# A change to a kernel

A Trainium2 kernel in Tile. Each change is traced through the code before it is run; then its result is given, and at the end why.

## The inputs

From the reference program:

~~~python
kernel_name = 'mk_conv_attn_hybrid_d2_conv_nchw384_bd3b13'
~~~

The reference program's inputs, by name, type and shape:

~~~text
x: float32 [8, 384, 32, 32]
L0_conv_norm_w: float32 [384]
L0_conv_in_proj_w: float32 [768, 384]
L0_conv_conv1d_w: float32 [384, 4]
L0_conv_conv1d_b: float32 [384]
L0_conv_x_proj_w: float32 [56, 384]
L0_conv_dt_proj_w: float32 [384, 24]
L0_conv_dt_proj_b: float32 [384]
L0_conv_A_log: float32 [384, 16]
L0_conv_D_param: float32 [384]
L0_conv_out_proj_w: float32 [384, 384]
L0_conv_scale_mod: float32 [1]
L0_conv_dw_w: float32 [384, 3, 3]
L0_conv_dw_b: float32 [384]
L0_conv_res_scale: float32 [1]
L1_attn_Wq: float32 [384, 384]
L1_attn_bq: float32 [384]
L1_attn_Wk: float32 [384, 384]
L1_attn_bk: float32 [384]
L1_attn_Wv: float32 [384, 384]
L1_attn_bv: float32 [384]
L1_attn_Wo: float32 [384, 384]
L1_attn_bo: float32 [384]
L1_ffn_c_fc_1: float32 [1536, 32]
L1_ffn_c_fc_2: float32 [1, 12]
L1_ffn_c_proj_1: float32 [32, 1536]
L1_ffn_c_proj_2: float32 [12, 1]
~~~

## The kernel

This version passes the check below. Parts that the changes do not touch are left out, as marked.

~~~python
from contextlib import ExitStack
import concourse.bass as bass
import concourse.tile as tile
from concourse import mybir
from concourse._compat import with_exitstack
from concourse.masks import make_causal_mask, make_identity
F32 = mybir.dt.float32
BF16 = mybir.dt.bfloat16
AF = mybir.ActivationFunctionType
ALU = mybir.AluOpType
AX = mybir.AxisListType
PSUM = bass.MemoryType.PSUM
DRAM = bass.MemoryType.DRAM
P = 128
B, C, H, W = 8, 384, 32, 32
L = H * W
CT = C // P
HALF = 512
NH = L // HALF
RH = HALF // W
NS = 16
# ... lines 22 to 27 stand in the diff
FT = FF // P
KI, KO = 32, 12
RG = P // KI
COLS = {}
_n = 0
for _name, _w in (
    ("norm_w", 1), ("conv1d_b", 1), ("dt_b", 1), ("D", 1), ("dw_b", 1),
    ("bq", 1), ("bk", 1), ("bo", 1), ("fc2", 1),
    ("conv1d_w", 4), ("dw_w", 9), ("A_log", NS),
):
    COLS[_name] = (_n, _w)
    _n += _w
NCOL = _n
@with_exitstack
def conv_attn_hybrid_kernel(
    ctx: ExitStack,
    tc: tile.TileContext,
    x: bass.AP,
    chan: bass.AP,
    in_wT: bass.AP,
    xp_wT: bass.AP,
    dt_wT: bass.AP,
    out_wT: bass.AP,
    scale_mod: bass.AP,
    res_scale: bass.AP,
    Wq: bass.AP,
    Wk: bass.AP,
    Wv: bass.AP,
    bv: bass.AP,
    Wo: bass.AP,
    fc1T: bass.AP,
    proj1T: bass.AP,
    proj2: bass.AP,
    out: bass.AP,
):
    nc = tc.nc
    const = ctx.enter_context(tc.tile_pool(name="const", bufs=1))
    dram = ctx.enter_context(tc.tile_pool(name="dram", bufs=1, space=DRAM))
    ident = const.tile([P, P], F32, name="ident")
    make_identity(nc, ident)
    ones = const.tile([P, P], F32, name="ones")
    nc.gpsimd.memset(ones, 1.0)
    eps6 = const.tile([P, 1], F32, name="eps6")
    nc.gpsimd.memset(eps6, 1e-6)
    eps5 = const.tile([P, 1], F32, name="eps5")
    nc.gpsimd.memset(eps5, 1e-5)
    cv = const.tile([P, CT, NCOL], F32, name="cv")
    nc.sync.dma_start(cv, chan.rearrange("(c p) k -> p c k", p=P))
    def col(name, c, k=0):
        i = COLS[name][0] + k
        return cv[:, c, i : i + 1]
    x1d = [dram.tile([C, L], F32, name=f"x1d_{b}", tag=f"x1d_{b}") for b in range(B)]
    def mm(out_, lhsT, rhs, first, last):
        nc.tensor.matmul(out_, lhsT=lhsT, rhs=rhs, start=first, stop=last)
    def rsqrt_mean(dst, ssum, eps):
        nc.scalar.activation(dst, ssum, AF.Ln, bias=eps, scale=1.0 / C)
# ... lines 84 to 95 stand in the diff
        w_xp = w0.tile([P, CT, P], F32, name="w_xp")
        nc.gpsimd.memset(w_xp, 0.0)
        xp_w = xp_wT.rearrange("(c p) e -> p c e", p=P)
        for c in range(CT):
            nc.sync.dma_start(w_xp[:, :, c * KI : c * KI + RANK], xp_w[:, :, 0:RANK])
        nc.sync.dma_start(w_xp[:, :, CT * KI : P], xp_w[:, :, RANK:XD])
        w_dt = w0.tile([P, P], F32, name="w_dt")
        for c in range(CT):
            nc.sync.dma_start(w_dt[c * KI : c * KI + RANK, :], dt_wT[:, c * P : (c + 1) * P])
        w_out = w0.tile([P, CT, C], F32, name="w_out")
        nc.sync.dma_start(w_out, out_wT.rearrange("(c p) e -> p c e", p=P))
        res = w0.tile([P, 1], F32, name="res")
        nc.sync.dma_start(res, res_scale.partition_broadcast(P))
        rsm = w0.tile([P, 1], F32, name="rsm")
        nc.sync.dma_start(rsm, scale_mod.partition_broadcast(P))
# ... lines 111 to 116 stand in the diff
            for j in range(GJ):
                nc.sync.dma_start(
                    nA[e * NS : (e + 1) * NS, :].rearrange("n (a j) -> n a j", j=GJ)[:, :, j],
                    chan.rearrange("(a e j) k -> e j k a", e=GC, j=GJ)[e, j, a0 : a0 + NS, :],
# ... lines 121 to 134 stand in the diff
        nc.gpsimd.memset(one, 1.0)
        for base, sign in ((0, 1), (NS - 1, -1)):
            nc.gpsimd.affine_select(
                one, one, pattern=[[-sign * NS, GC]], compare_op=ALU.is_ge, fill=0.0, base=base,
                channel_multiplier=sign,
# ... lines 140 to 416 stand in the diff
    sm = ctx.enter_context(tc.tile_pool(name="sm", bufs=6))
    psp_ = ctx.enter_context(tc.tile_pool(name="psp", bufs=3, space=PSUM))
    psc_ = ctx.enter_context(tc.tile_pool(name="psc", bufs=2, space=PSUM))
    wts = {}
    for name, src in (("q", Wq), ("k", Wk), ("v", Wv), ("o", Wo)):
        wts[name] = w1.tile([P, CT, C], F32, name=f"w_{name}")
        nc.sync.dma_start(wts[name], src.rearrange("(c p) e -> p c e", p=P))
    bvb = w1.tile([P, C], F32, name="bvb")
    nc.sync.dma_start(bvb, bv.partition_broadcast(P))
    w_fc1 = w1.tile([P, FT // RG, P], F32, name="w_fc1")
    for r in range(RG):
        nc.sync.dma_start(
            w_fc1[r * KI : (r + 1) * KI], fc1T.rearrange("i (a r e) -> r i a e", r=RG, e=P)[r]
        )
    w_p1 = w1.tile([P, FT, KI], F32, name="w_p1")
    nc.sync.dma_start(w_p1, proj1T.rearrange("(f p) i -> p f i", p=P))
    neg = w1.tile([P, P], F32, name="neg")
    make_causal_mask(nc, neg, mask_val=-1e30)
    kr1 = w1.tile([P, CT, RG, KI], F32, name="kr1")
    for c in range(CT):
        nc.vector.tensor_scalar_mul(kr1[:, c], ones.rearrange("p (r i) -> p r i", i=KI), col("fc2", c))
        for base, sign in ((c * P, 1), (KO - 1 - c * P, -1)):
            nc.gpsimd.affine_select(
                kr1[:, c], kr1[:, c], pattern=[[0, RG], [-sign * KO, KI]], compare_op=ALU.is_ge, fill=0.0,
                base=base, channel_multiplier=sign,
            )
    kr2 = w1.tile([P, C], F32, name="kr2")
    nc.sync.dma_start(kr2, proj2.partition_broadcast(P))
    for r in range(RG):
        k2 = kr2[r * KI : (r + 1) * KI]
        for base, sign in ((0, 1), (KO - 1, -1)):
            nc.gpsimd.affine_select(
                k2, k2, pattern=[[sign, C]], compare_op=ALU.is_ge, fill=0.0, base=base,
                channel_multiplier=-sign * KO,
            )
    def pair(name):
        return psp_.tile([P, 2, HALF], F32, tag="s", name=name)
    def wide(name):
        return pair(name).rearrange("p a t -> p (a t)")
    def halves():
        return [slice(hf * HALF, (hf + 1) * HALF) for hf in range(NH)]
    def layernorm(dst, src, n):
        pm = wide(f"pm_{n}")
        for hs in halves():
            for c in range(CT):
                mm(pm[:, hs], ones, src[:, c, hs], c == 0, c == CT - 1)
        for c in range(CT):
            nc.vector.scalar_tensor_tensor(dst[:, c, :], pm, -1.0 / C, src[:, c, :], ALU.mult, ALU.add)
        pv = wide(f"pv_{n}")
        sqs = []
        for c in range(CT):
            sq = att.tile([P, L], F32, tag="w4k", name=f"lsq_{n}_{c}", bufs=5)
            nc.scalar.activation(sq, dst[:, c, :], AF.Square)
            sqs.append(sq)
        for hs in halves():
            for c in range(CT):
                mm(pv[:, hs], ones, sqs[c][:, hs], c == 0, c == CT - 1)
        rs = att.tile([P, L], F32, tag="w4k", name=f"lrs_{n}", bufs=5)
        rsqrt_mean(rs, pv, eps5)
        for c in range(CT):
            nc.gpsimd.tensor_mul(dst[:, c, :], dst[:, c, :], rs)
    def start(b):
        x1 = tok.tile([P, CT, L], F32, tag="x1", name=f"x1_{b}")
        nc.sync.dma_start(x1, x1d[b].rearrange("(c p) t -> p c t", p=P))
        xn = tok.tile([P, CT, L], F32, tag="xn", name=f"xn_{b}")
        layernorm(xn, x1, f"a{b}")
        qT = tok.tile([P, CT, L], F32, tag="qT", name=f"qT_{b}", bufs=1)
        kT = tok.tile([P, CT, L], F32, tag="kT", name=f"kT_{b}", bufs=1)
        v = tok.tile([P, L // P, C], F32, tag="v", name=f"v_{b}", bufs=1)
        for m in range(CT):
            for w, dst in (("q", qT), ("k", kT)):
                pq = wide(f"p{w}_{b}_{m}")
                for hs in halves():
                    for c in range(CT):
                        mm(pq[:, hs], wts[w][:, c, m * P : (m + 1) * P], xn[:, c, hs], c == 0, c == CT - 1)
                if w == "q":
                    nc.vector.tensor_scalar(
                        dst[:, m, :], pq, col("bq", m), HD**-0.5, ALU.add, ALU.mult
                    )
                else:
                    nc.scalar.activation(dst[:, m, :], pq, AF.Identity, bias=col("bk", m))
        for t in range(L // P):
            pv = psc_.tile([P, HALF], F32, tag="c", name=f"pvv_{b}_{t}")
            for c in range(CT):
                mm(pv[:, 0:C], xn[:, c, t * P : (t + 1) * P], wts["v"][:, c, :], c == 0, c == CT - 1)
            nc.vector.tensor_add(v[:, t, :], pv[:, 0:C], bvb)
        return x1, qT, kT, v
    def attend(b, hp, hf, qT, kT, v, cT):
        pc = psc_.tile([P, HALF], F32, tag="c", name=f"pc_{b}_{hp}_{hf}")
        nq = HALF // P
        n = f"{b}_{hp}_{hf}"
        top, bottom = slice(0, HD), slice(HD, P)
        pT = att.tile([P, 2, (hf + 1) * nq, nq, P], F32, tag=f"pT{hf}", name=f"pT_{n}", bufs=1)
        for qi in range(nq):
            i = hf * nq + qi
            nk = (i + 1) * P
            segs = [(k0, min(nk, k0 + HALF)) for k0 in range(0, nk, HALF)]
            ss = []
            nmax = sm.tile([P, 2, 2], F32, tag="nmax", name=f"nmax_{n}_{qi}")
            for g, (k0, k1) in enumerate(segs):
                s = pair(f"s_{n}_{qi}_{g}")
                ss.append(s)
                diag = k1 == nk
                for hh, r in enumerate((top, bottom)):
                    mm(s[:, hh, 0 : k1 - k0], qT[r, hp, i * P : nk], kT[r, hp, k0:k1], True, not diag)
                if diag:
                    for hh in range(2):
                        mm(s[:, hh, i * P - k0 : k1 - k0], ident, neg, False, True)
                nc.vector.tensor_reduce(nmax[:, g, :], s[:, :, 0 : k1 - k0], AX.X, ALU.max, negate=True)
# ... lines 526 to 528 left out
            p = att.tile([P, 2, L], F32, tag="w8k", name=f"p_{n}_{qi}", bufs=2)
            for hh in range(2):
                for g, (k0, k1) in enumerate(segs):
                    nc.scalar.activation(
                        p[:, hh, k0:k1], ss[g][:, hh, 0 : k1 - k0], AF.Exp, bias=nmax[:, 0, hh : hh + 1],
# ... lines 534 to 538 left out
            for hh in range(2):
                nc.gpsimd.tensor_scalar(
                    p[:, hh, 0:nk], p[:, hh, 0:nk], den[:, 0, hh : hh + 1], 1.0, ALU.mult, ALU.mult
                )
                for j0 in range(0, i + 1, 4):
                    j1 = min(i + 1, j0 + 4)
                    t = psc_.tile([P, 4, P], F32, tag="c", name=f"t_{n}_{hh}_{qi}_{j0}")
                    for j in range(j0, j1):
                        nc.tensor.transpose(t[:, j - j0, :], p[:, hh, j * P : (j + 1) * P], ident)
                    if j0 == 0:
                        nc.vector.tensor_copy(pT[:, hh, j0:j1, qi, :], t[:, 0 : j1 - j0, :])
                    else:
                        nc.scalar.copy(pT[:, hh, j0:j1, qi, :], t[:, 0 : j1 - j0, :])
        nj = (hf + 1) * nq
        for j in range(nj):
            q0 = max(0, j - hf * nq)
            for hh, r in enumerate((top, bottom)):
                head = 2 * hp + hh
                mm(
                    pc[r, q0 * P : HALF],
# ... lines 559 to 563 left out
        nc.scalar.copy(cT[:, hp, hf * HALF : (hf + 1) * HALF], pc)
    def project(b, x1, cT):
        for m in range(CT):
            po = wide(f"po_{b}_{m}")
            for hs in halves():
                for c in range(CT):
                    mm(po[:, hs], wts["o"][:, c, m * P : (m + 1) * P], cT[:, c, hs], c == 0, c == CT - 1)
            nc.vector.scalar_tensor_tensor(x1[:, m, :], po, col("bo", m), x1[:, m, :], ALU.add, ALU.add)
    def feed_forward(b, x1):
        xn = tok.tile([P, CT, L], F32, tag="xn", name=f"xn2_{b}")
        layernorm(xn, x1, f"f{b}")
        y = att.tile([P, L], F32, tag="y", name=f"y_{b}", bufs=1)
        py = wide(f"pyf_{b}")
        for hs in halves():
            for c in range(CT):
                mm(py[:, hs], kr1[:, c].rearrange("p r i -> p (r i)"), xn[:, c, hs], c == 0, c == CT - 1)
        nc.vector.tensor_copy(y, py)
        z = att.tile([P, L], F32, tag="y2", name=f"zf_{b}", bufs=1)
        for hf, hs in enumerate(halves()):
            pz = psc_.tile([P, HALF], F32, tag="c", name=f"pzf_{b}_{hf}")
            for a in range(FT // RG):
                for r0 in range(0, RG, 2):
                    ph = pair(f"ph_{b}_{hf}_{a}_{r0}")
                    for r in (r0, r0 + 1):
                        rows_ = slice(r * KI, (r + 1) * KI)
                        mm(ph[:, r - r0, :], w_fc1[rows_, a, :], y[rows_, hs], True, True)
                    g = att.tile([P, 2, HALF], F32, tag="w4k", name=f"g_{b}_{hf}_{a}_{r0}", bufs=5)
                    nc.scalar.activation(g, ph, AF.Gelu)
                    for r in (r0, r0 + 1):
                        mm(
                            pz[r * KI : (r + 1) * KI, :], w_p1[:, a * RG + r, :], g[:, r - r0, :], a == 0,
                            a == FT // RG - 1,
                        )
            nc.vector.tensor_copy(z[:, hs], pz)
        ob = out[b].rearrange("(c p) h w -> c p (h w)", p=P)
        for m in range(CT):
            pe = wide(f"pe_{b}_{m}")
            for hs in halves():
                mm(pe[:, hs], kr2[:, m * P : (m + 1) * P], z[:, hs], True, True)
            nc.vector.tensor_add(x1[:, m, :], pe, x1[:, m, :])
            nc.sync.dma_start(ob[m], x1[:, m, :])
    for b in range(B):
        x1, qT, kT, v = start(b)
        cT = tok.tile([P, CT, L], F32, tag="xn", name=f"cT_{b}")
        for hp in range(HEADS // 2):
            for hf in range(NH):
# ... lines 610 to 612 left out
def _layout(i):
    import numpy as np
    g = {k: np.asarray(a) for k, a in i.items()}
    l0, at, ff = "L0_conv_", "L1_attn_", "L1_ffn_"
    cols = {
        "norm_w": g[l0 + "norm_w"],
        "conv1d_b": g[l0 + "conv1d_b"],
        "dt_b": g[l0 + "dt_proj_b"],
        "D": g[l0 + "D_param"],
        "dw_b": g[l0 + "dw_b"],
        "bq": g[at + "bq"],
        "bk": g[at + "bk"],
        "bo": g[at + "bo"],
        "fc2": np.tile(g[ff + "c_fc_2"].reshape(-1), KI),
        "conv1d_w": g[l0 + "conv1d_w"],
        "dw_w": g[l0 + "dw_w"].reshape(C, 9),
        "A_log": g[l0 + "A_log"],
    }
    chan = np.concatenate([cols[k].reshape(C, w) for k, (_, w) in COLS.items()], axis=1)
    return {
        "x": g["x"],
        "chan": chan,
# ... lines 635 to 640 left out
        "Wq": g[at + "Wq"],
        "Wk": g[at + "Wk"],
        "Wv": g[at + "Wv"],
# ... lines 644 to 649 left out
_OUT = ((B, C, H, W), "float32")
def kernel(**inputs):
# ... lines 652 to 655 left out
    arrays, args = {}, []
    for name, a in _layout(inputs).items():
        a = np.ascontiguousarray(a)
        arrays[f"in_{name}"] = a
        args.append(nc.dram_tensor(f"in_{name}", a.shape, mybir.dt.from_np(a.dtype), kind="ExternalInput").ap())
    args.append(nc.dram_tensor("out_0", _OUT[0], mybir.dt.from_np(np.dtype(_OUT[1])), kind="ExternalOutput").ap())
# ... lines 662 to 665 left out
~~~

## The check

Each version is built for the chip and then run in the instruction-level simulator with its race detector on. The run must end, and the outputs must be finite and agree with the reference within bounds. A version can fail by a data race, a semaphore race, a deadlock, NaN or inf, wrong values, a read of memory that it has not written, or a refusal by the build. The simulator fills memory that was never written with NaN and refuses most reads of bytes that still belong to an earlier tile. Tile gives a tile its slot at its first write; tiles of one tag take their slots in the order in which the code first writes them, while other ready work may be reordered; a deadlock over slots is found when the kernel is built.

## Change 1, to the kernel above

~~~diff
--- before.py
+++ after.py
@@ -22,6 +22,9 @@
 RANK = 24
 GC = P // NS
 GJ = 4
+TAPS = 4
+WP = W + 2
+PADDED = (H + 2) * WP
 XD = RANK + 2 * NS
 HEADS, HD = 6, 64
 FF = 1536
@@ -84,12 +87,11 @@
         nc.scalar.activation(dst, dst, AF.Exp, scale=-0.5)
     with ExitStack() as s0:
         w0 = s0.enter_context(tc.tile_pool(name="w0", bufs=1))
-        big = s0.enter_context(tc.tile_pool(name="big", bufs=1))
-        tmp = s0.enter_context(tc.tile_pool(name="tmp", bufs=4))
-        scan = s0.enter_context(tc.tile_pool(name="scan", bufs=2))
+        bg = s0.enter_context(tc.tile_pool(name="bg", bufs=2))
+        scan = s0.enter_context(tc.tile_pool(name="scan", bufs=1))
         dsc = s0.enter_context(tc.tile_pool(name="dsc", bufs=1, space=DRAM))
-        psm = s0.enter_context(tc.tile_pool(name="psm", bufs=2, space=PSUM))
-        psd = s0.enter_context(tc.tile_pool(name="psd", bufs=2, space=PSUM))
+        psm = s0.enter_context(tc.tile_pool(name="psm", bufs=3, space=PSUM))
+        psb = s0.enter_context(tc.tile_pool(name="psb", bufs=3, space=PSUM))
         psy = s0.enter_context(tc.tile_pool(name="psy", bufs=1, space=PSUM))
         w_in = w0.tile([P, CT, 2 * C], F32, name="w_in")
         nc.sync.dma_start(w_in, in_wT.rearrange("(c p) e -> p c e", p=P))
@@ -111,6 +113,9 @@
         nc.vector.tensor_mul(rsm, rsm, res)
         hres = w0.tile([P, 1], F32, name="hres")
         nc.vector.tensor_scalar_mul(hres, res, 0.5)
+        hdw = w0.tile([P, CT, 1], F32, name="hdw")
+        i0 = COLS["dw_b"][0]
+        nc.vector.tensor_scalar_mul(hdw, cv[:, :, i0 : i0 + 1], 0.5)
         a0 = COLS["A_log"][0]
         nA = w0.tile([P, C // GC], F32, name="nA")
         for e in range(GC):
@@ -121,14 +126,10 @@
                 )
         nc.scalar.activation(nA, nA, AF.Exp)
         nc.vector.tensor_scalar_mul(nA, nA, -1.0)
-        dup32 = w0.tile([P, GC, NS], F32, name="dup32")
+        dup8 = w0.tile([P, GC, 1], F32, name="dup8")
         dup = w0.tile([P, P], BF16, name="dup")
-        nc.vector.tensor_reduce(
-            dup32[:, :, 0], ident.rearrange("p (a e) -> p e a", e=GC), AX.X, ALU.max
-        )
-        nc.vector.tensor_copy(
-            dup.rearrange("p (e n) -> p e n", n=NS), dup32[:, :, 0:1].to_broadcast([P, GC, NS])
-        )
+        nc.vector.tensor_reduce(dup8[:, :, 0], ident.rearrange("p (a e) -> p e a", e=GC), AX.X, ALU.max)
+        nc.vector.tensor_copy(dup.rearrange("p (e n) -> p e n", n=NS), dup8.to_broadcast([P, GC, NS]))
         sel = w0.tile([P, GJ, GC, GJ], F32, name="sel")
         nc.gpsimd.memset(sel, 0.0)
         one = w0.tile([P, GC], F32, name="one")
@@ -140,277 +141,405 @@
             )
         for j in range(GJ):
             nc.vector.tensor_copy(sel[:, j, :, j], one)
-        dg1 = w0.tile([P, CT, 4, P], F32, name="dg1")
-        dg2 = w0.tile([P, CT, 9, P], F32, name="dg2")
-        for c in range(CT):
-            for k in range(4):
-                nc.vector.tensor_scalar_mul(dg1[:, c, k, :], ident, col("conv1d_w", c, k))
-            for k in range(9):
-                nc.gpsimd.tensor_scalar_mul(dg2[:, c, k, :], ident, col("dw_w", c, k))
-        def d32(name):
-            return [dsc.tile([C, L], F32, name=f"{name}_{b}", tag=f"{name}_{b}") for b in range(B)]
-        dud = d32("dud")
+        eye32 = w0.tile([P, KI], F32, name="eye32")
+        nc.vector.tensor_reduce(eye32, ident.rearrange("p (a m) -> p m a", m=KI), AX.X, ALU.max)
+        NG = C // KI
+        wc = []
+        for d in range(2):
+            tap = w0.tile([P, NG], F32, name=f"tap_{d}")
+            for k in range(TAPS):
+                i = COLS["conv1d_w"][0] + (TAPS - 1 - k if d else k)
+                nc.sync.dma_start(tap[k * KI : (k + 1) * KI, :], chan.rearrange("(g p) k -> k p g", p=KI)[i])
+            w = w0.tile([P, NG, KI], F32, name=f"wc_{d}")
+            nc.vector.tensor_mul(
+                w, eye32.unsqueeze(1).to_broadcast([P, NG, KI]), tap.unsqueeze(2).to_broadcast([P, NG, KI])
+            )
+            wc.append(w)
+        R3 = 3 * KI
+        tap2 = w0.tile([P, 3, NG], F32, name="tap2")
+        for dx in range(3):
+            for dy in range(3):
+                i = COLS["dw_w"][0] + dy * 3 + dx
+                nc.sync.dma_start(
+                    tap2[dx * KI : (dx + 1) * KI, dy, :], chan.rearrange("(g p) k -> k p g", p=KI)[i]
+                )
+        wd = w0.tile([P, 3, NG, KI], F32, name="wd")
+        for dy in range(3):
+            nc.vector.tensor_mul(
+                wd[0:R3, dy], eye32[0:R3].unsqueeze(1).to_broadcast([R3, NG, KI]),
+                tap2[0:R3, dy, :].unsqueeze(2).to_broadcast([R3, NG, KI]),
+            )
+        def d32(name, n=B):
+            return [dsc.tile([C, L], F32, name=f"{name}_{b}", tag=f"{name}_{b}") for b in range(n)]
+        usd = d32("usd")
         zd = d32("zd")
         based = d32("based")
         ygd = d32("ygd")
+        urd = [dsc.tile([C, L + 6], F32, name=f"urd_{b}", tag=f"urd_{b}") for b in range(2)]
+        xpd = [dsc.tile([C, PADDED], F32, name=f"xpd_{b}", tag=f"xpd_{b}") for b in range(2)]
         ded = [[dsc.tile([C, L], F32, name=f"ded_{b}_{d}", tag=f"ded_{b}_{d}") for d in range(2)] for b in range(B)]
         dusd = [
             [dsc.tile([3, C, L], BF16, name=f"dusd_{b}_{d}", tag=f"dusd_{b}_{d}") for d in range(2)]
             for b in range(B)
         ]
         bcd = [[dsc.tile([2 * NS, L], F32, name=f"bcd_{b}_{d}", tag=f"bcd_{b}_{d}") for d in range(2)] for b in range(B)]
-        def t2k(name):
-            return tmp.tile([P, HALF], F32, tag="t2k", name=name)
-        def t6k(name, dt=F32):
-            return tmp.tile([P, CT, HALF], dt, tag="t6k", name=name, bufs=7)
+        zero = w0.tile([P, CT, 3], F32, name="zero")
+        nc.gpsimd.memset(zero, 0.0)
+        for i in range(2):
+            for o in (0, L + 3):
+                nc.sync.dma_start(
+                    urd[i].rearrange("(c p) t -> p c t", p=P)[:, :, o : o + 3], zero
+                )
+        def t4(name):
+            return bg.tile([P, L], F32, tag="t4", name=name, bufs=12)
         def ps(name):
             return psm.tile([P, HALF], F32, tag="m", name=name)
-        def halfof(t, hf):
-            return t.rearrange("(c p) t -> p c t", p=P)[:, :, hf * HALF : (hf + 1) * HALF]
-        def rows(t, c, hf, dy=0, dx=0):
-            return t[:, c, 1 + hf * RH + dy : 1 + hf * RH + dy + RH, 1 + dx : 1 + dx + W]
         def grid(t):
             return t.rearrange("p (r w) -> p r w", w=W)
+        def half(hf):
+            return slice(hf * HALF, (hf + 1) * HALF)
+        def chans(c):
+            return slice(c * P, (c + 1) * P)
+        def inside(t, c, hf):
+            return t[:, c].rearrange("p (h w) -> p h w", w=WP)[:, 1 + hf * RH : 1 + (hf + 1) * RH, 1 : 1 + W]
+        class Later:
+            def __init__(self):
+                self.at, self.queue = 0, []
+            def put(self, *args):
+                self.queue.append((self.at + 2, args))
+            def step(self):
+                self.at += 1
+                while self.queue and self.queue[0][0] <= self.at:
+                    nc.sync.dma_start(*self.queue.pop(0)[1])
+            def flush(self):
+                while self.queue:
+                    nc.sync.dma_start(*self.queue.pop(0)[1])
+        later = Later()
         def inputs(b):
-            xp = big.tile([P, CT, H + 2, W + 2], F32, tag="xp", name=f"xp_{b}")
-            ur = big.tile([P, CT, L + 6], F32, tag="ur", name=f"ur_{b}")
-            nc.gpsimd.memset(xp[:, :, 0 : H + 2 : H + 1, :], 0.0)
-            nc.gpsimd.memset(xp[:, :, 1 : H + 1, 0 : W + 2 : W + 1], 0.0)
-            nc.gpsimd.memset(ur[:, :, 0:3], 0.0)
-            nc.gpsimd.memset(ur[:, :, L + 3 : L + 6], 0.0)
-            xb = x[b].rearrange("(c p) h w -> p c (h w)", p=P)
+            xp = bg.tile([P, CT, PADDED], F32, tag="x14", name=f"xp_{b}", bufs=1)
+            xg = xp.rearrange("p c (h w) -> p c h w", w=WP)
+            xt, sq = [], []
+            for c in range(CT):
+                t = t4(f"xt_{b}_{c}")
+                nc.sync.dma_start(t, x[b, chans(c)].rearrange("p h w -> p (h w)"))
+                xt.append(t)
+            nc.gpsimd.memset(xg[:, :, 0 : H + 2 : H + 1, :], 0.0)
+            nc.gpsimd.memset(xg[:, :, 1 : H + 1, 0 : W + 2 : W + 1], 0.0)
+            yield 3
+            for c in range(CT):
+                t = t4(f"sq_{b}_{c}")
+                nc.scalar.activation(t, xt[c], AF.Square)
+                sq.append(t)
+                yield 1
+            pss = []
             for hf in range(NH):
-                xt = t6k(f"xt_{b}_{hf}")
-                nc.sync.dma_start(xt, xb[:, :, hf * HALF : (hf + 1) * HALF])
-                pss = ps(f"pss_{b}_{hf}")
+                t = ps(f"pss_{b}_{hf}")
                 for c in range(CT):
-                    sq = t2k(f"sq_{b}_{hf}_{c}")
-                    nc.scalar.activation(sq, xt[:, c, :], AF.Square)
-                    mm(pss, ones, sq, c == 0, c == CT - 1)
-                yield
-                rs = t2k(f"rs_{b}_{hf}")
-                rsqrt_mean(rs, pss, eps6)
+                    mm(t, ones, sq[c][:, half(hf)], c == 0, c == CT - 1)
+                pss.append(t)
+                yield 2.6
+            for t in pss:
+                rsqrt_mean(t, t, eps6)
+            yield 2
+            for hf in range(NH):
                 for c in range(CT):
                     nc.vector.scalar_tensor_tensor(
-                        rows(xp, c, hf), grid(xt[:, c, :]), col("norm_w", c), grid(rs),
+                        inside(xp, c, hf), grid(xt[c][:, half(hf)]), col("norm_w", c), grid(pss[hf]),
                         ALU.mult, ALU.mult,
                     )
-                yield
-                for m in range(CT):
-                    pu = ps(f"pu_{b}_{hf}_{m}")
+                yield 2
+            for c in range(CT):
+                later.put(xpd[b % 2][chans(c)], xp[:, c])
+            for m in range(CT):
+                ut = t4(f"ut_{b}_{m}")
+                for hf in range(NH):
+                    pu = ps(f"pu_{b}_{m}_{hf}")
                     for c in range(CT):
-                        mm(grid(pu), w_in[:, c, m * P : (m + 1) * P], rows(xp, c, hf), c == 0, c == CT - 1)
-                    nc.scalar.copy(ur[:, m, 3 + hf * HALF : 3 + (hf + 1) * HALF], pu)
-                    yield
-            du_ = big.tile([P, CT, L], F32, tag="du", name=f"du_{b}")
+                        mm(grid(pu), w_in[:, c, chans(m)], inside(xp, c, hf), c == 0, c == CT - 1)
+                    nc.scalar.copy(ut[:, half(hf)], pu)
+                    yield 2.6
+                later.put(urd[b % 2][chans(m), 3 : 3 + L], ut)
+            zs = []
+            for m in range(CT):
+                z = t4(f"z_{b}_{m}")
+                for hf in range(NH):
+                    pz = ps(f"pz_{b}_{m}_{hf}")
+                    for c in range(CT):
+                        mm(grid(pz), w_in[:, c, C + m * P : C + (m + 1) * P], inside(xp, c, hf), c == 0, c == CT - 1)
+                    nc.scalar.copy(z[:, half(hf)], pz)
+                    yield 2.6
+                zs.append(z)
+            later.flush()
+            us = [[t4(f"u_{b}_{d}_{c}") for c in range(CT)] for d in range(2)]
+            HT = HALF + 3
+            for c in range(CT):
+                for hf in range(NH):
+                    ct = bg.tile([P, GJ, HT], F32, tag="t8", name=f"ct_{b}_{c}_{hf}")
+                    src = urd[b % 2][chans(c)].rearrange("(g p) t -> p g t", p=KI)
+                    for k in range(TAPS):
+                        o = hf * HALF + k
+                        nc.sync.dma_start(ct[k * KI : (k + 1) * KI], src[:, :, o : o + HT])
+                    if c == 0 and hf == 0:
+                        for z in zs:
+                            nc.scalar.activation(z, z, AF.Silu)
+                        for m in range(CT):
+                            later.put(zd[b][chans(m)], zs[m])
+                        yield 5
+                    for d in range(2):
+                        pc = ps(f"pc_{b}_{c}_{hf}_{d}")
+                        for g in range(RG):
+                            mm(
+                                pc[g * KI : (g + 1) * KI, :], wc[d][:, c * RG + g, :],
+                                ct[:, g, 3 * d : 3 * d + HALF], True, True,
+                            )
+                        nc.scalar.activation(us[d][c][:, half(hf)], pc, AF.Identity, bias=col("conv1d_b", c))
+                        yield 1
             for d in range(2):
+                for c in range(CT):
+                    nc.scalar.activation(us[d][c], us[d][c], AF.Silu)
+            yield 7
+            yield from local(b, xp)
+            for d in range(2):
+                yield from steps_of(b, d, us)
+        def local(b, xp):
+            HW = (RH + 2) * WP
+            for c in range(CT):
+                xr = t4(f"xr_{b}_{c}")
+                nc.sync.dma_start(xr, x[b, chans(c)].rearrange("p h w -> p (h w)"))
                 for hf in range(NH):
-                    yield from unit(b, d, hf, ur, du_)
-            yield from gate_and_local(b, xp)
-        n_inputs = 10 + 32 + 30
-        def unit(b, d, hf, ur, du_):
-            n = f"{b}_{d}_{hf}"
-            hs = slice(hf * HALF, (hf + 1) * HALF)
-            u = t6k(f"u_{n}")
-            for c in range(CT):
-                pc = ps(f"pc_{n}_{c}")
-                for k in range(4):
-                    o = hf * HALF + (k if d == 0 else 6 - k)
-                    mm(pc, dg1[:, c, k, :], ur[:, c, o : o + HALF], k == 0, k == 3)
-                nc.scalar.activation(u[:, c, :], pc, AF.Identity, bias=col("conv1d_b", c))
-                yield
-            nc.scalar.activation(u, u, AF.Silu)
-            px = ps(f"px_{n}")
-            for c in range(CT):
-                mm(px, w_xp[:, c, :], u[:, c, :], c == 0, c == CT - 1)
-            xd = tmp.tile([P, HALF], F32, tag="xd", name=f"xd_{n}", bufs=2)
-            nc.scalar.copy(xd, px)
-            nc.sync.dma_start(bcd[b][d][:, hs], xd[CT * KI : P, :])
-            yield
-            e, de = t6k(f"e_{n}"), t6k(f"de_{n}")
-            for c in range(CT):
-                pd = ps(f"pd_{n}_{c}")
-                r = slice(c * KI, c * KI + RANK)
-                mm(pd, w_dt[r, :], xd[r, :], True, True)
-                nc.scalar.activation(e[:, c, :], pd, AF.Abs, bias=col("dt_b", c))
-                nc.scalar.activation(de[:, c, :], pd, AF.Relu, bias=col("dt_b", c))
-            yield
-            nc.scalar.activation(e, e, AF.Exp, scale=-1.0)
-            ln = t6k(f"ln_{n}")
-            nc.scalar.activation(ln, e, AF.Ln, bias=ones[:, 0:1])
-            cor = t6k(f"cor_{n}")
-            nc.vector.tensor_scalar(cor, e, 1.0, 1.0, ALU.add, ALU.subtract)
-            nc.gpsimd.tensor_sub(cor, e, cor)
-            nc.gpsimd.tensor_add(de, de, cor)
-            yield
-            nc.gpsimd.tensor_add(de, de, ln)
-            for r in range(RG):
-                nc.sync.dma_start(
-                    ded[b][d].rearrange("(c a r) t -> r a c t", a=KI, r=RG)[r, :, :, hs], de[r * KI : (r + 1) * KI]
-                )
-            nc.gpsimd.tensor_mul(de, de, u)
-            for c in range(CT):
-                if d == 0:
-                    nc.scalar.mul(du_[:, c, hs], u[:, c, :], col("D", c))
-                else:
+                    dt_ = bg.tile([P, GJ, HW], F32, tag="t10", name=f"dt_{b}_{c}_{hf}")
+                    src = xpd[b % 2][chans(c)].rearrange("(g p) t -> p g t", p=KI)
+                    for dx in range(3):
+                        o = hf * RH * WP + dx
+                        nc.sync.dma_start(dt_[dx * KI : (dx + 1) * KI, :, 0 : HW - 2], src[:, :, o : o + HW - 2])
+                    yield 0.5
+                    pw = ps(f"pw_{b}_{c}_{hf}")
+                    for dy in range(3):
+                        for g in range(RG):
+                            rhs = dt_[0:R3, g, dy * WP : (dy + RH) * WP].rearrange("p (r w) -> p r w", w=WP)
+                            mm(
+                                grid(pw[g * KI : (g + 1) * KI, :]), wd[0:R3, dy, c * RG + g, :], rhs[:, :, 0:W],
+                                dy == 0, dy == 2,
+                            )
+                    nc.scalar.activation(pw, pw, AF.Tanh, scale=0.5, bias=hdw[:, c, :])
+                    yield 2.6
                     nc.vector.scalar_tensor_tensor(
-                        du_[:, c, hs], u[:, c, :], col("D", c), du_[:, c, hs], ALU.mult, ALU.add
-                    )
-            if d == 1:
-                nc.sync.dma_start(halfof(dud[b], hf), du_[:, :, hs])
-            yield
-            for k in range(3):
-                part = t6k(f"part_{n}_{k}", BF16)
-                if k < 2:
-                    nc.scalar.copy(part, de)
-                    nc.gpsimd.tensor_sub(de, de, part)
-                else:
-                    nc.scalar.copy(part, de)
-                nc.sync.dma_start(halfof(dusd[b][d][k], hf), part)
-            yield
-        def gate_and_local(b, xp):
-            zs, lfs = [], []
-            for hf in range(NH):
-                z = t6k(f"z_{b}_{hf}")
-                for m in range(CT):
-                    pz = ps(f"pz_{b}_{hf}_{m}")
-                    for c in range(CT):
-                        mm(grid(pz), w_in[:, c, C + m * P : C + (m + 1) * P], rows(xp, c, hf), c == 0, c == CT - 1)
-                    nc.scalar.copy(z[:, m, :], pz)
-                    yield
-                zs.append(z)
-            for hf in range(NH):
-                lf = t6k(f"lf_{b}_{hf}")
-                for m in range(CT):
-                    pw = ps(f"pw_{b}_{hf}_{m}")
-                    for k in range(9):
-                        mm(grid(pw), dg2[:, m, k, :], rows(xp, m, hf, k // 3 - 1, k % 3 - 1), k == 0, k == 8)
-                        if k % 3 == 2:
-                            yield
-                    nc.scalar.activation(lf[:, m, :], pw, AF.Identity, bias=col("dw_b", m))
-                lfs.append(lf)
-            for hf in range(NH):
-                nc.scalar.activation(zs[hf], zs[hf], AF.Silu)
-                nc.sync.dma_start(halfof(zd[b], hf), zs[hf])
-                nc.scalar.activation(lfs[hf], lfs[hf], AF.Tanh, scale=0.5)
-            for hf in range(NH):
-                lf = lfs[hf]
-                for m in range(CT):
-                    xr = t2k(f"xr_{b}_{hf}_{m}")
-                    nc.sync.dma_start(
-                        xr, x[b, m * P : (m + 1) * P].rearrange("p h w -> p (h w)")[:, hf * HALF : (hf + 1) * HALF]
+                        grid(pw), grid(pw), 1.0, inside(xp, c, hf), ALU.add, ALU.mult
                     )
                     nc.vector.scalar_tensor_tensor(
-                        grid(lf[:, m, :]), grid(lf[:, m, :]), 1.0, rows(xp, m, hf), ALU.add, ALU.mult
+                        xr[:, half(hf)], pw, hres, xr[:, half(hf)], ALU.mult, ALU.add
                     )
-                    nc.vector.scalar_tensor_tensor(xr, lf[:, m, :], hres, xr, ALU.mult, ALU.add)
-                    nc.sync.dma_start(based[b][m * P : (m + 1) * P, hf * HALF : (hf + 1) * HALF], xr)
-                    yield
-        def scans(b, step):
-            bc = []
-            for d in range(2):
-                t = scan.tile([P, 2, L], F32, tag=f"bc{d}", name=f"bc_{b}_{d}", bufs=1)
-                for k in range(2):
-                    nc.sync.dma_start(
-                        t[:, k, :], bcd[b][d][k * NS : (k + 1) * NS, :].unsqueeze(0).to_broadcast([GC, NS, L])
+                    yield 1.3
+                later.put(based[b][chans(c)], xr)
+        def steps_of(b, d, us):
+            xd = t4(f"xd_{b}_{d}")
+            for hf in range(NH):
+                px = ps(f"px_{b}_{d}_{hf}")
+                for c in range(CT):
+                    mm(px, w_xp[:, c, :], us[d][c][:, half(hf)], c == 0, c == CT - 1)
+                nc.scalar.copy(xd[:, half(hf)], px)
+                yield 2.6
+            later.put(bcd[b][d], xd[CT * KI : P, :])
+            if d == 0:
+                for c in range(CT):
+                    t = t4(f"us_{b}_{c}")
+                    nc.gpsimd.tensor_add(t, us[0][c], us[1][c])
+                    later.put(usd[b][chans(c)], t)
+                    yield 2.3
+            for c in range(CT):
+                n = f"{b}_{d}_{c}"
+                e, de = t4(f"e_{n}"), t4(f"de_{n}")
+                r = slice(c * KI, c * KI + RANK)
+                for hf in range(NH):
+                    pd = ps(f"pd_{n}_{hf}")
+                    mm(pd, w_dt[r, :], xd[r, half(hf)], True, True)
+                    nc.scalar.activation(e[:, half(hf)], pd, AF.Abs, bias=col("dt_b", c))
+                    nc.scalar.activation(de[:, half(hf)], pd, AF.Relu, bias=col("dt_b", c))
+                    yield 1.4
+                nc.scalar.activation(e, e, AF.Exp, scale=-1.0)
+                ln = t4(f"ln_{n}")
+                nc.scalar.activation(ln, e, AF.Ln, bias=ones[:, 0:1])
+                yield 2
+                nc.gpsimd.tensor_add(de, de, ln)
+                cor = t4(f"cor_{n}")
+                nc.vector.tensor_scalar(cor, e, 1.0, 1.0, ALU.add, ALU.subtract)
+                yield 2.3
+                nc.gpsimd.tensor_sub(cor, e, cor)
+                yield 2.3
+                nc.gpsimd.tensor_add(de, de, cor)
+                to = ded[b][d].rearrange("(c a r) t -> r c a t", a=KI, r=RG)
+                for r in range(RG):
+                    later.put(to[r, c], de[r * KI : (r + 1) * KI])
+                yield 2.3
+                du = us[d][c]
+                nc.gpsimd.tensor_mul(du, de, du)
+                yield 2.3
+                for k in range(3):
+                    part = bg.tile([P, L], BF16, tag="t2", name=f"part_{n}_{k}")
+                    nc.scalar.copy(part, du)
+                    later.put(dusd[b][d][k, chans(c)], part)
+                    yield 1
+                    if k < 2:
+                        nc.gpsimd.tensor_sub(du, du, part)
+                        yield 2.3
+        def finish_image(b):
+            yg = []
+            for c in range(CT):
+                t = t4(f"yg_{b}_{c}")
+                nc.sync.dma_start(t, ygd[b][chans(c)])
+                yg.append(t)
+            yield 3
+            for m in range(CT):
+                xo = t4(f"xo_{b}_{m}")
+                nc.sync.dma_start(xo, based[b][chans(m)])
+                yield 0.5
+                for hf in range(NH):
+                    pg = ps(f"pg_{b}_{m}_{hf}")
+                    for c in range(CT):
+                        mm(pg, w_out[:, c, chans(m)], yg[c][:, half(hf)], c == 0, c == CT - 1)
+                    nc.vector.scalar_tensor_tensor(
+                        xo[:, half(hf)], pg, rsm, xo[:, half(hf)], ALU.mult, ALU.add
                     )
-                bc.append(t)
-            for c in range(CT):
-                y = psy.tile([P, NH, HALF], F32, tag="y", name=f"y_{b}_{c}")
-                for d in range(2):
-                    n = f"{b}_{c}_{d}"
-                    srcs = dusd[b][d][:, c * P : (c + 1) * P, :].rearrange("k (r e j) t -> k r j e t", r=RG, e=GC)
-                    ch = ded[b][d][c * P : (c + 1) * P, :].rearrange("(e g) t -> g e t", e=GC)
-                    for j in range(GJ):
-                        du3 = scan.tile([P, L], BF16, tag="du3", name=f"du3_{n}_{j}", bufs=4)
-                        for r in range(RG):
-                            nc.sync.dma_start(du3[r * KI : r * KI + 3 * GC], srcs[:, r, j])
-                        hs_ = []
-                        for r in range(RG):
-                            hs_.append(group_scan(f"{n}_{j}_{r}", c, d, j, r, ch, du3, bc[d]))
-                            if r == RG - 1:
-                                for hf in range(NH):
-                                    for q in range(RG):
-                                        mm(
-                                            y[q * KI : (q + 1) * KI, hf, :], sel[:, j].rearrange("p e i -> p (e i)"),
-                                            hs_[q][:, hf * HALF : (hf + 1) * HALF],
-                                            d == 0 and j == 0, d == 1 and j == GJ - 1,
-                                        )
-                            step()
-                yt = scan.tile([P, L], F32, tag="yt", name=f"yt_{b}_{c}", bufs=1)
-                zt = scan.tile([P, L], F32, tag="zt", name=f"zt_{b}_{c}", bufs=1)
-                nc.sync.dma_start(yt, dud[b][c * P : (c + 1) * P, :])
-                nc.sync.dma_start(zt, zd[b][c * P : (c + 1) * P, :])
-                nc.vector.tensor_add(yt, y.rearrange("p a t -> p (a t)"), yt)
-                nc.gpsimd.tensor_mul(yt, yt, zt)
-                nc.sync.dma_start(ygd[b][c * P : (c + 1) * P, :], yt)
-        n_steps = CT * 2 * GJ * RG
-        def group_scan(n, c, d, j, r, ch, du3, bc):
-            dA = scan.tile([P, L], F32, tag="dA", name=f"dA_{n}", bufs=5)
-            nc.sync.dma_start(dA, ch[j * RG + r].unsqueeze(1).to_broadcast([GC, NS, L]))
-            g = c * (P // GC) + r * GJ + j
-            nc.scalar.activation(dA, dA, AF.Exp, scale=nA[:, g : g + 1])
-            b_ = psd.tile([P, L], F32, tag="b", name=f"b_{n}")
-            rr = slice(r * KI, r * KI + 3 * GC)
-            for hf in range(NH):
-                hs = slice(hf * HALF, (hf + 1) * HALF)
-                mm(b_[:, hs], dup[rr, :], du3[rr, hs], True, True)
-            nc.vector.tensor_mul(b_, b_, bc[:, 0, :])
-            h = scan.tile([P, L], F32, tag="h", name=f"h_{n}", bufs=6)
-            rev = slice(None, None, -1) if d else slice(None)
-            nc.vector.tensor_tensor_scan(h[:, rev], dA[:, rev], b_[:, rev], 0.0, ALU.mult, ALU.add)
-            nc.gpsimd.tensor_mul(h, h, bc[:, 1, :])
-            return h
-        def finish_image(b):
-            for hf in range(NH):
-                yg = t6k(f"yg_{b}_{hf}")
-                nc.sync.dma_start(yg, halfof(ygd[b], hf))
-                for m in range(CT):
-                    xr = t2k(f"xo_{b}_{hf}_{m}")
-                    nc.sync.dma_start(xr, based[b][m * P : (m + 1) * P, hf * HALF : (hf + 1) * HALF])
-                    pg = ps(f"pg_{b}_{hf}_{m}")
-                    for c in range(CT):
-                        mm(pg, w_out[:, c, m * P : (m + 1) * P], yg[:, c, :], c == 0, c == CT - 1)
-                    nc.vector.scalar_tensor_tensor(xr, pg, rsm, xr, ALU.mult, ALU.add)
-                    nc.sync.dma_start(x1d[b][m * P : (m + 1) * P, hf * HALF : (hf + 1) * HALF], xr)
-                    yield
-        n_finish = 6
+                    yield 2.6
+                later.put(x1d[b][chans(m)], xo)
         class Beside:
-            def __init__(self):
-                self.gens, self.total, self.done, self.steps = [], 0, 0, 0
-            def add(self, gen, n):
-                self.gens.append(gen)
-                self.total += n
+            def __init__(self, *gens):
+                self.gens, self.done, self.total = list(gens), 0.0, None
             def one(self):
                 while self.gens:
-                    try:
-                        next(self.gens[0])
-                        return
-                    except StopIteration:
-                        self.gens.pop(0)
-            def step(self):
-                self.steps += 1
-                while self.done * n_steps < self.total * self.steps:
-                    self.one()
-                    self.done += 1
+                    w = next(self.gens[0], None)
+                    if w is not None:
+                        self.done += w
+                        return True
+                    self.gens.pop(0)
+                return False
+            def upto(self, amount):
+                while self.done < amount and self.one():
+                    pass
             def finish(self):
-                while self.gens:
-                    self.one()
-        first = inputs(0)
-        for _ in range(42):
-            next(first)
-        for b in range(B):
-            beside = Beside()
-            if b == 0:
-                beside.add(first, 30)
-            else:
-                beside.add(finish_image(b - 1), n_finish)
-            if b + 1 < B:
-                beside.add(inputs(b + 1), n_inputs)
-            scans(b, beside.step)
+                while self.one():
+                    later.step()
+        NSTEP = CT * 2 * GJ * RG
+        tiles = {}
+        def parts(k):
+            b, s = divmod(k, NSTEP)
+            return b, s // (2 * GJ * RG), s // (GJ * RG) % 2, s // RG % GJ, s % RG
+        def load(k):
+            b, c, d, j, r = parts(k)
+            if r == 0:
+                du3 = tiles["du3", k // RG] = scan.tile([P, L], BF16, tag="du3", name=f"du3_{k}", bufs=4)
+                src = dusd[b][d][:, chans(c)].rearrange("k (r e j) t -> k r j e t", r=RG, e=GC)
+                for q in range(RG):
+                    nc.sync.dma_start(du3[q * KI : q * KI + 3 * GC], src[:, q, j])
+            dA = tiles["dA", k] = scan.tile([P, L], F32, tag="dA", name=f"dA_{k}", bufs=6)
+            src = ded[b][d][chans(c)].rearrange("(e g) t -> g e t", e=GC)[j * RG + r]
+            nc.sync.dma_start(dA, src.unsqueeze(1).to_broadcast([GC, NS, L]))
+        def load_bc(b, d):
+            t = tiles["bc", b, d] = scan.tile([P, 2, L], F32, tag=f"bc{d}", name=f"bc_{b}_{d}")
+            for k in range(2):
+                nc.sync.dma_start(
+                    t[:, k, :], bcd[b][d][k * NS : (k + 1) * NS, :].unsqueeze(0).to_broadcast([GC, NS, L])
+                )
+        def decay(k):
+            b, c, d, j, r = parts(k)
+            g = c * (P // GC) + r * GJ + j
+            nc.scalar.activation(tiles["dA", k], tiles["dA", k], AF.Exp, scale=nA[:, g : g + 1])
+        def spread(k):
+            b, c, d, j, r = parts(k)
+            rr = slice(r * KI, r * KI + 3 * GC)
+            for hf in (1, 0) if d else (0, 1):
+                t = tiles["b", k, hf] = psb.tile([P, HALF], F32, tag="b", name=f"b_{k}_{hf}")
+                mm(t, dup[rr, :], tiles["du3", k // RG][rr, half(hf)], True, True)
+        def recur(k):
+            b, c, d, j, r = parts(k)
+            h = tiles["h", k] = scan.tile([P, L], F32, tag="h", name=f"h_{k}", bufs=6)
+            dA, bc = tiles.pop(("dA", k)), tiles["bc", b, d]
+            rev = slice(None, None, -1) if d else slice(None)
+            order = (1, 0) if d else (0, 1)
+            bs = {hf: tiles.pop(("b", k, hf)) for hf in order}
+            for hf in order:
+                nc.vector.tensor_mul(bs[hf], bs[hf], bc[:, 0, half(hf)])
+            for hf in order:
+                at = HALF if d else HALF - 1
+                first = 0.0 if hf == order[0] else h[:, at : at + 1]
+                nc.vector.tensor_tensor_scan(
+                    h[:, half(hf)][:, rev], dA[:, half(hf)][:, rev], bs[hf][:, rev], first, ALU.mult, ALU.add
+                )
+            nc.gpsimd.tensor_mul(h, h, bc[:, 1, :])
+        def sums(k):
+            b, c, d, j, r = parts(k)
+            if d == 0 and j == 0:
+                tiles["y"] = psy.tile([P, NH, HALF], F32, tag="y", name=f"y_{b}_{c}")
+            y = tiles["y"]
+            hs = [tiles.pop(("h", k - RG + 1 + q)) for q in range(RG)]
+            for hf in range(NH):
+                for q in range(RG):
+                    mm(
+                        y[q * KI : (q + 1) * KI, hf, :], sel[:, j].rearrange("p e i -> p (e i)"),
+                        hs[q][:, half(hf)], d == 0 and j == 0, d == 1 and j == GJ - 1,
+                    )
+        def load_gate(k):
+            b, c, d, j, r = parts(k)
+            tiles["us"] = scan.tile([P, L], F32, tag="us", name=f"yt_{b}_{c}")
+            nc.sync.dma_start(tiles["us"], usd[b][chans(c)])
+            tiles["zt"] = scan.tile([P, L], F32, tag="zt", name=f"zt_{b}_{c}")
+            nc.sync.dma_start(tiles["zt"], zd[b][chans(c)])
+        def gate(k):
+            b, c, d, j, r = parts(k)
+            t, y = tiles["us"], tiles["y"]
+            nc.vector.scalar_tensor_tensor(
+                t, t, col("D", c), y.rearrange("p a t -> p (a t)"), ALU.mult, ALU.add
+            )
+            nc.gpsimd.tensor_mul(t, t, tiles["zt"])
+            later.put(ygd[b][chans(c)], t)
+        NK = B * NSTEP
+        PER_C = 2 * GJ * RG
+        with tc.manual_schedule():
+            beside = Beside(inputs(0))
             beside.finish()
-        for _ in finish_image(B - 1):
-            pass
+            later.flush()
+            for d in range(2):
+                load_bc(0, d)
+            for k in range(6):
+                load(k)
+            for k in range(2):
+                decay(k)
+            spread(0)
+            for k in range(NK + 6):
+                b, s = divmod(k, NSTEP)
+                if k < NK:
+                    if s == 0:
+                        gens = ([inputs(b + 1)] if b + 1 < B else []) + ([finish_image(b - 1)] if b else [])
+                        beside = Beside(*gens)
+                        amount = (330 if b + 1 < B else 0) + (20 if b else 0)
+                    if b + 1 < B and s == NSTEP - 8:
+                        load_bc(b + 1, 0)
+                    if b and s == 6:
+                        load_bc(b, 1)
+                if 6 <= k + 5 < NK:
+                    load(k + 5)
+                if k + 2 < NK:
+                    decay(k + 2)
+                if k + 1 < NK:
+                    spread(k + 1)
+                if k < NK:
+                    recur(k)
+                if 2 <= k < NK + 2 and (k - 2) % RG == RG - 1:
+                    sums(k - 2)
+                if 4 <= k < NK + 4 and (k - 4) % PER_C == PER_C - 1:
+                    gate(k - 4)
+                if k < NK and s % PER_C == PER_C - 12:
+                    load_gate(k)
+                later.step()
+                if k < NK:
+                    beside.upto(amount * (s - 7) / (NSTEP - 20))
+                    if s == NSTEP - 9:
+                        beside.finish()
+                        later.flush()
+            later.flush()
+            beside = Beside(finish_image(B - 1))
+            beside.finish()
+            later.flush()
     w1 = ctx.enter_context(tc.tile_pool(name="w1", bufs=1))
     tok = ctx.enter_context(tc.tile_pool(name="tok", bufs=2))
     att = ctx.enter_context(tc.tile_pool(name="att", bufs=2))
~~~

### Trace

1. Hunks in order. Constants: `TAPS`, `WP` = 34, `PADDED` = 34·34 = 1156. Pools: `big`/`tmp` become `bg`; `scan` defaults to one buffer; PSUM is `psm` 3, `psb` 3, `psy` 1. New `hdw`. `dup32` becomes `dup8`. The diagonal weights become `wc`, `wd` over 32-channel groups, with `tap`, `tap2`, `eye32`. DRAM: `usd`, `urd`, `xpd` added, `dud` gone. The `inputs`/`local`/`steps_of`/`finish_image` generators run beside a hand-pipelined scan, stores are delayed by `Later`, and all of it sits in `tc.manual_schedule()`.

2. PSUM: `psm` 3 tiles of [P,512] fp32 = 3 banks, `psb` 3, `psy` one [P,2,512] = 2. Total 8 of 8. It fits.

3. SBUF in bytes per partition, rounded to 32.
const: 512+512+32+32+480 = 1568.
w0: w_in 9216, w_xp 1536, w_dt 512, w_out 4608, res/rsm/hres/hdw 128, nA 192, dup8 32, dup 256, sel 512, one 32, eye32 128, taps 128, wc 3072, tap2 160, wd 4608, zero 64 = 25184.
bg: t4 12·4096 = 49152, x14 13888, t8 2·8256 = 16512, t10 2·9792 = 19584, t2 4096 = 103232.
scan: du3 8192, dA 24576, bc0+bc1 16384, h 24576, us+zt 8192 = 81920.
Sum 211904. The Trainium skill's SBUF page gives about 208 KiB usable, so about 1,000 bytes remain. Tight, but inside.

4. Conv1d: does row block k hold tap k? `ct[k*KI:(k+1)*KI]` loads from `o = hf*HALF + k`, so column t holds padded index hf·512+k+t, which is the old forward offset. For d=1 the slice starts at 3 and the tap is `TAPS - 1 - k`: old tap k'=3-k at offset 6-k' = 3+k. Equal. The furthest read is 512+3+515 = 1030 = L+6. Columns 0..2 and L+3..L+5 come from `zero`, the middle from `later.put(urd...)`, and `later.flush()` stands before the first `ct` load.

5. Depthwise: `dt_` receives 610 of 612 columns, and rows 0..95 only. The last matmul row starts at 17·34 = 578 and reads 32, ending at 610. The unwritten 610 and 611 are cut by `rhs[:, :, 0:W]`. The source end is 546+610 = 1156. `wd` and `tap2` are read at `0:R3`, all written. Tap `dy*3+dx` matches the old `k // 3`, `k % 3`. Tanh takes scale 0.5 and bias 0.5·dw_b, the same argument as before.

6. Accumulation flags in `pw`: four groups are open in one bank, but each `pw[g*KI:(g+1)*KI]` is its own 32-partition quadrant. The PSUM page makes a first matmul's clear cover the bank only on the quadrants written, so the groups are independent. `pc` and `y` follow the same shape.

7. Operand legality. `scalar_tensor_tensor(inside(xp...), grid(xt...), ..., grid(pss[hf]))` has one PSUM tensor. `recur` multiplies PSUM by SBUF; the scan takes `dA` from SBUF and `bs` from PSUM. `gate` has only `y` in PSUM. GpSimd sees only `h`, `bc`, `us`, `zt` and t4 tiles, all SBUF.

8. Split scan carry. d=0: half 0, then half 1 with `h[:, 511:512]`. d=1: order (1,0), reversed; half 1 ends at column 512, and `at = HALF` = 512. The multiplication by C follows both halves, so the carry is unscaled. Gate: D·(u0+u1)+y equals the old sum.

9. Pipeline slots. At k=0, `spread(1)` stands before `recur(0)`: b_0_0, b_0_1, b_1_0 fill `psb`, and b_1_1 needs a slot freed by a scan written later. Is that a cycle? The waiting matmul is on TensorE; `recur(0)` on VectorE needs only b_0_*, whose matmuls precede it on TensorE. `h_0` has a slot and `dA_0` was decayed before the loop. It resolves across independent queues. It would not if slot grants had to follow program text across engines; no printed line says so.

10. `h`, 6 slots: `sums(3)` is issued at k=5 after `recur(5)`, which takes the sixth; `recur(6)` takes h_0 afterwards. On TensorE, `spread(6)` stands before `sums(3)` and needs only `recur(5)`. `dA`, 6 slots: `load(6)` at k=1 follows `recur(0)`. `y`: reopened at k=37, `gate` read it at k=35. `bc1` for image b loads at s=6, after its last use at s=95 before, and is first needed at s=16.

11. Delayed stores: can a load on the sync queue wait for a t4 slot whose store is behind it on that queue? `xt` begins after flushes. `xr`: us 6 plus z 3 plus 3 = 12, and the z stores left long before. `yg`, `xo`: few live tiles. None blocks.

12. ACT-written t4 tiles: in `steps_of` d=0, us 6, xd, three sums, e, de make 12, so `ln` needs the first sum's store issued. `ln` is 9.7 work units after that put; two steps allow at most 2·350/76 = 9.21, so the store is issued by then.

13. `part`, 2 slots: part_2 starts 6.6 units after part_0's put, inside 9.21, so its copy can be traced before part_0's store. The copy on ACT then waits for a store on the sync queue at step k+2. Ahead of that store stands `load(k+7)`, needing `recur(k+1)`, which precedes the copy's place in `upto(k+1)` and needs decay(k+1), already on ACT. No engine cycle. Like step 9, it rests on per-engine order.

14. DRAM handoffs: `ygd` for the last channel tile is put at s=3 of the next image and issued at s=5; `finish_image` first runs at s=8. `dusd`, `ded`, `bcd` of b+1 are flushed at s=87, `load_bc` at 88, and the first `load` at 91. `usd` and `zd` are stored in the same phase, before s=20 of the next image.

15. Weighing: arithmetic, bounds and space close. The riskiest new access is the fourth `psb` tile in `spread(k+1)`, closed by `bs = {hf: tiles.pop(("b", k, hf)) for hf in order}`, whose tiles `recur(k)` consumes without anything later on TensorE. What remains is a slot deadlock at build if manual order is strict across engines, then the thin SBUF margin. A pass is forecast.

Verdict before the run: it passes the check (chance of passing: 66 in 100).

### Result

The version passed the check. It also gave the right result on a Trainium2 chip.

## Why change 1 passed

A near version deadlocked:

~~~text
DeadlockException: Deadlock detected!
Tile cor_0_0_0_683 (needed by I-684, InstTensorScalarPtr from kernel.py::364) is waiting for a slot of tag 't4' of pool 'bg' (bufs=10); all of that tag's slots are held by de_0_0_0_670, e_0_0_0_669, ln_0_0_0_681, u_0_0_0_400, u_0_0_1_401, u_0_0_2_402, u_0_1_0_403, u_0_1_1_404, u_0_1_2_405, xd_0_0_648.
Tile pd_0_0_2_1_744 (needed by I-745, InstMatmult from kernel.py::84) is waiting for a slot of tag 'm' of pool 'psm' (bufs=3); all of that tag's slots are held by pd_0_0_1_0_705, pd_0_0_1_1_710, pd_0_0_2_0_739.
If the tiles on a line above must be live at the same time, raise bufs= for their tag or give some of them another tag.
[cut]
~~~

From that version to this one:

~~~diff
--- before.py
+++ after.py
@@ -192,5 +192,5 @@
                 )
         def t4(name):
-            return bg.tile([P, L], F32, tag="t4", name=name, bufs=10)
+            return bg.tile([P, L], F32, tag="t4", name=name, bufs=12)
         def ps(name):
             return psm.tile([P, HALF], F32, tag="m", name=name)
@@ -361,12 +361,11 @@
                 nc.scalar.activation(ln, e, AF.Ln, bias=ones[:, 0:1])
                 yield 2
+                nc.gpsimd.tensor_add(de, de, ln)
                 cor = t4(f"cor_{n}")
                 nc.vector.tensor_scalar(cor, e, 1.0, 1.0, ALU.add, ALU.subtract)
-                yield 1
+                yield 2.3
                 nc.gpsimd.tensor_sub(cor, e, cor)
                 yield 2.3
                 nc.gpsimd.tensor_add(de, de, cor)
-                yield 2.3
-                nc.gpsimd.tensor_add(de, de, ln)
                 to = ded[b][d].rearrange("(c a r) t -> r c a t", a=KI, r=RG)
                 for r in range(RG):
@@ -534,5 +533,5 @@
                 later.step()
                 if k < NK:
-                    beside.upto(amount * (s + 1 - 2) / (NSTEP - 16))
+                    beside.upto(amount * (s - 7) / (NSTEP - 20))
                     if s == NSTEP - 9:
                         beside.finish()
~~~

The place that the near version's message names is the first pass of `steps_of(b, 0, us)`. Six `us` tiles, `xd`, `e`, `de`, `ln` and `cor` share tag `t4`: once the three sums are stored, that is 11 live tiles in the near version's order.

The near version has `bufs=10`. Its message lists exactly the first ten as holders, with `cor_0_0_0_683` waiting. Nothing written before `cor` could free one: `e` is read by `tensor_sub(cor, e, cor)`, and `ln` and `de` by additions after it. `xd` is still needed for the next `pd`, and the `us` tiles for later multiplies or for direction 1. The deciding rule, from the code and the message, is that a tag needs a slot for every tile whose last use follows the waiting tile's first write and cannot run before it.

`bufs=12` covers the 11. Moving `nc.gpsimd.tensor_add(de, de, ln)` ahead of `cor` also makes `ln` releasable first, so the demand at `cor` falls to 10. Either edit alone should remove this line; neither was run alone.

The `pd_0_0_2_1_744` line is likely a consequence: the three `psm` tiles wait for `e` and `de` tiles that cannot get `t4` slots behind the blocked `cor`.

The correct result on the chip agrees with the simulator's pass.

The trace in hindsight. Step 12 came nearest: it counts `us` 6, `xd`, three sums, `e`, `de` as 12, but stops at `ln` and never counts `cor`, the tile the near version blocks on. The ordering of `ln` before `cor` is not examined.

Step 14 is false at "issued at s=5". `gate` puts the store with `self.at + 2` before `later.step()` in the same iteration, so it is issued at s=4. Its "first runs at s=8" holds only for the last image; otherwise `finish_image` queues behind `inputs(b + 1)`.

Step 7 is false at "GpSimd sees only `h`, `bc`, `us`, `zt` and t4 tiles": `nc.gpsimd.tensor_sub(du, du, part)` reads a tile of tag `t2`, and the memsets of `xg` write the tile of tag `x14`. Both are in SBUF, so its conclusion stands.

Steps 9 and 13 assumed slot grants work across engine queues; the build settles that, and that the allocation of step 3 fits.

To carry over. When several temporaries share one tag, count the live tiles at the first write of each, through the last one written, and check which earlier tile has its final read before that write.
